# A change to a kernel

A Trainium2 kernel in raw Bass. Each change is traced through the code before it is run; then its result is given, and at the end why.

## The kernel

This version passes the check below. Parts that the changes do not touch are left out, as marked.

~~~python
import concourse.bass as bass
from concourse import mybir
from contextlib import ExitStack
def gnn_kernel(nc, x, adj, w0, b0, w3, b3, u3, c3, w4, b4, w5, b5, u5, c5, out):
    F32 = mybir.dt.float32
    F16 = mybir.dt.float16
    I32 = mybir.dt.int32
    ACT = mybir.ActivationFunctionType
    ALU = mybir.AluOpType
    BATCHES, NODES, D = x.shape
    P = 128
    BLOCKS = NODES // P
    HALF = NODES // 2
    HB = BLOCKS // 2
# ... lines 15 to 18 left out
    EPS = 1e-5
    K_A0, K_S1, K_S2, K_A1, K_S3, K_B1, K_S4 = range(7)
# ... lines 21 to 27 stand in the diff
    SIDES = (slice(0, 4, 3), slice(1, 3))
    SCALE16 = 1024.0
# ... lines 30 to 41 left out
    with ctx:
# ... lines 43 to 50 left out
        t_hi = sb("t_hi", [P, KS, HB, HALF], F16)
        t_lo = sb("t_lo", [P, KS, HB, HALF], F16)
# ... lines 53 to 58 left out
        ones = sb("ones", [P, P])
        block_max = sb("block_max", [P, BLOCKS])
        tops = sb("tops", [P, 2])
        top_diag = sb("top_diag", [P, 2, P])
        top = sb("top", [P, 2])
# ... lines 64 to 84 left out
        t2_rows = s16[:, :, :, :].rearrange("p s q n -> p (s q n)").bitcast(F32).rearrange(
            "p (b q k) -> p b q k", b=HB, k=HB)
        nx_hi = sb("nx_hi", [P, 8, HB, D], F16)
        nx_lo = sb("nx_lo", [P, 8, HB, D], F16)
        ny_hi = sb("ny_hi", [P, 8, HB, D], F16)
# ... lines 90 to 98 stand in the diff
        m_hi = sb("m_hi", [P, 4, HALF], F16)
        m_lo = sb("m_lo", [P, 4, HALF], F16)
        rh = sb("rh", [P, 4, HALF])
        m_sum = rh
# ... lines 103 to 108 stand in the diff
        rstd = two("rstd", [P, 2 * BLOCKS])
        var_eps = two("var_eps", [P, 2 * BLOCKS])
        newton = two("newton", [P, 2 * BLOCKS])
        shift = two("shift", [P, 2 * BLOCKS])
        ps_a, ps_b, ps_c = bank("ps_a"), bank("ps_b"), bank("ps_c")
# ... lines 114 to 117 left out
        L_BANK = {0: ps_v[0], 3: ps_v[1], 2: ps_u[0], 1: ps_u[1]}
        END_BANK = {0: ps_u[0], 3: ps_u[1], 2: ps_u[2], 1: ps_a}
# ... lines 120 to 125 stand in the diff
        b0_in = sem("b0_in")
        adj_in_done = [sem(f"adj_in_done{k}") for k in range(BLOCKS)]
# ... lines 128 to 130 left out
        top_ready = sem("top_ready")
# ... lines 132 to 135 left out
        wT_done = sem("wT_done")
        w_hi_done = sem("w_hi_done")
        w_lo_done = sem("w_lo_done")
        bias_done = sem("bias_done")
        adjT_done = sem("adjT_done")
        t_sum_done = sem("t_sum_done")
        t_hi_done = sem("t_hi_done")
        t_lo_done = sem("t_lo_done")
# ... lines 144 to 151 left out
        prod_done = sem("prod_done")
# ... lines 153 to 155 left out
        l0_done = sem("l0_done")
        end_done = sem("end_done")
        evac_done = sem("evac_done")
        m_hi_done = sem("m_hi_done")
# ... lines 160 to 166 left out
        n_hi_done = [sem(f"n_hi_done{layer}") for layer in range(2)]
        c_done = sem("c_done")
        m_lo_done = sem("m_lo_done")
# ... lines 170 to 177 left out
        x1_ready = sem("x1_ready")
# ... lines 179 to 181 left out
        n_sum_done = [sem(f"n_sum_done{layer}") for layer in range(2)]
        n_lo_done = [sem(f"n_lo_done{layer}") for layer in range(2)]
# ... lines 184 to 187 left out
        def quarter(t, q):
            return t[:, HB * q:HB * (q + 1), :]
        def flat(t):
            return t.rearrange("p b d -> p (b d)")
        def rows(t, b0_, k0):
# ... lines 193 to 200 stand in the diff
            layer(0, 0)
            layer(0, 1)
# ... lines 203 to 227 left out
            return ROUNDS * p + 2 + 2 * t + slot + (slot + 1 if t == END and not final(p) else 0)
        def g_layer(p, slot):
# ... lines 230 to 235 stand in the diff
        def sums_made(s):
            p, t, slot = step_of(s)
# ... lines 238 to 240 left out
        def moments(e, p, layer, slot):
# ... lines 242 to 244 left out
            def wait_apart(done):
                e.wait_ge(op, c + done)
                e.sem_inc(moment_asked, 1)
# ... lines 248 to 271 left out
                e.tensor_tensor(r[:, :], r[:, :], t[:, :], op=ALU.mult).then_inc(op, 1)
            e.wait_ge(op, c + MOMENT_OPS - 1)
# ... lines 274 to 282 stand in the diff
                if p > 1:
# ... lines 284 to 293 stand in the diff
        block = ctx.enter_context(nc.Block())
        @block.sync
        def _(sp):
            def batches(p, slot):
                return slice(4 * p + 2 * slot, 4 * p + 2 * slot + 2)
# ... lines 299 to 305 stand in the diff
                             x_dram[:, batches(p, slot), :]).then_inc(x_loaded[n % 4], 16)
            def store(p, slot):
                n = n_layer(p, slot)
                sp.wait_ge(out_ready, 2 * n + 2)
                sp.dma_start(out_dram[:, batches(p, slot), :],
                             xr[n % 4].rearrange("p (n b) d -> p n (b d)", n=2)
                             ).then_inc(stored[n % 4], 16)
            def turn(p, t, slot, g):
                s, e = n_step(p, t, slot), n_sum(p, t, slot)
                if t == 0 and slot == 0:
                    for k in range(2):
                        sp.wait_ge(first_in[1][k], 4 * 16 * (p + 1))
# ... lines 318 to 395 left out
        def _(pool):
# ... lines 397 to 401 left out
            def scale_weights():
# ... lines 403 to 422 left out
                for w, by, also in ((WZR, GATES, m_inv[:, :]), (WR, GATES, m_inv[:, :]), (WV, CAND, m_inv[:, :]),
                                    (UZR, GATES, 1.0 / SCALE16), (UV, CAND, 1.0 / SCALE16)):
                    last = nc.gpsimd.tensor_scalar(w_raw[:, w, :], w_raw[:, w, :], w_scale[:, by:by + 1], also,
# ... lines 426 to 437 left out
        def _(pe):
            pe.wait_ge(ident_done, 2)
            def transpose_rows(k, js=range(HB)):
                for j in js:
                    unit = HB * T_RANK[k] + j
# ... lines 443 to 449 stand in the diff
                    for i in range(HB):
                        last = nc.tensor.transpose(ps_adj[unit % len(ps_adj)][:, i * P:(i + 1) * P],
                                                   T_ROWS[k][:, j, :, i], ident[:, :])
# ... lines 453 to 458 stand in the diff
                last.then_inc(wT_done, 1)
            def block_product(k, a_hi, a_lo, js=range(HB)):
                opens, o = k in OPENS, P_BANK[k]
                for j in js:
                    for n, (a, b) in enumerate(((a_hi, t_hi), (a_hi, t_lo), (a_lo, t_hi))):
                        last = nc.tensor.matmul(o[:, :], a[:, PLACE[k], j, :], b[:, k, j, :],
                                                start=(opens and j == 0 and n == 0), stop=(j == HB - 1 and n == 2),
                                                skip_group_check=not opens)
# ... lines 467 to 473 stand in the diff
                elif k == K_S2:
                    pe.wait_ge(evac_done, 3 * g + 1)
                elif k == K_S3:
                    pe.wait_ge(evac_done, 3 * g + 2)
                elif k == K_B1:
# ... lines 479 to 484 stand in the diff
                n = n_layer(p, slot)
                if js[0] == 0:
                    bank_free(g_layer(p, slot), k)
                    pe.wait_ge(n_hi_done[0], split_count(n, k))
                    pe.wait_ge(n_lo_done[0], split_count(n, k))
                block_product(k, ny_hi, ny_lo, js)
            def rest_of_layer(p, slot):
                layer_product(p, slot, K_S1)
                layer_product(p, slot, K_S2)
                layer_product(p, slot, K_A1, range(HB // 2))
                layer_product(p, slot, K_S3)
                layer_product(p, slot, K_A1, range(HB // 2, HB))
                layer_product(p, slot, K_B1)
# ... lines 498 to 503 stand in the diff
                    pe.wait_ge(n_lo_done[1], split_count(n, k))
# ... lines 505 to 518 left out
            def r_product(g, q):
                pe.wait_ge(m_hi_done, 4 * g + POS[q] + 1)
                pe.wait_ge(m_lo_done, 4 * g + POS[q] + 1)
                product(U_BANK[q], WR, m_hi, m_lo, q, start=False).then_inc(r_done, 1)
            def z_product(s, q):
                pe.wait_ge(r_ready, 4 * s + POS[q] + 1)
                product(U_BANK[q], WZR, m_hi, m_lo, q, start=False, reopen=True).then_inc(z_done, 1)
            def v_product(s, q):
                if 4 * s + POS[q] >= 2:
                    pe.wait_ge(cand_ready, 4 * s + POS[q] - 1)
                product(V_BANK[q], WV, m_hi, m_lo, q, stop=False)
                pe.wait_ge(rh_hi_done, 4 * s + POS[q] + 1)
                pe.wait_ge(rh_lo_done, 4 * s + POS[q] + 1)
# ... lines 532 to 539 stand in the diff
                    nc.tensor.matmul(out_block, m_hi[:, q, c], w_hi[:, L0, :], start=True, stop=False)
# ... lines 541 to 584 stand in the diff
                    v_product(s, 2)
                    v_product(s, 1)
                    rest_of_layer(p, slot)
            def step(p, t, slot):
                g, s, before = g_step(p, t, slot), n_step(p, t, slot), layer_before(p, t, slot)
                step_product(p, t, slot, K_A0)
# ... lines 591 to 593 left out
                else:
# ... lines 595 to 600 stand in the diff
                step_product(p, t, slot, K_S2)
                step_product(p, t, slot, K_A1)
                step_product(p, t, slot, K_S3)
# ... lines 604 to 608 left out
                if before is not None:
                    pe.wait_ge(x1_ready, 4 * n_layer(*before) + 4)
# ... lines 611 to 634 left out
            for q in QUARTERS:
                pe.wait_ge(h_ready, 2 * s + 1 + POS[q] // 2)
                for k in range(HB):
                    last = nc.tensor.transpose(END_BANK[q][:, k * P:(k + 1) * P], h[1][:, q, k * P:(k + 1) * P],
                                               ident[:, :])
                last.then_inc(end_done, 1)
        @block.scalar
        def _(act):
            act.dma_start(w_raw[:, L0, :], w0).then_inc(w0_in, 16)
            nc.scalar.preload_act_table(ACT.Sigmoid)
            act.wait_ge(adj_in_done[HB - 1], 16)
            for n, w in enumerate((w3, w4, w5)):
                act.dma_start(w_in[:, 2 * n:2 * n + 2, :], w.rearrange("o (a c) -> o a c", a=2)
                              ).then_inc(weights_in, 16)
            for k, w in ((UZR, u3), (UV, u5)):
                act.dma_start(w_raw[:, k, :], w).then_inc(weights_in, 16)
# ... lines 651 to 661 stand in the diff
                act.wait_ge(w0_in, 16)
                nc.scalar.activation(w_hi[:, L0, :], w_raw[:, L0, :], ACT.Identity, scale=top_scale[:, 1:2]
                                     ).then_inc(w_hi_done, 1)
            def round_turned_weights():
                act.wait_ge(wT_done, 1)
                nc.scalar.activation(w_hi[:, 1:5, :].rearrange("p k d -> p (k d)"), ps_u[0][:, :], ACT.Copy)
                nc.scalar.activation(w_hi[:, 5, :], ps_u[1][:, 0:D], ACT.Copy).then_inc(w_hi_done, 1)
            def ysc_free(p, layer, slot):
                if layer == 0 and slot == 0 and p > 0:
                    act.wait_ge(n_lo_done[1], 4 * n_layer(p - 1, 1) + 4)
                elif layer == 0 and slot == 1:
                    act.wait_ge(n_lo_done[0], 4 * n_layer(p, 0) + 4)
# ... lines 674 to 677 left out
            def normalise(p, layer, slot, quarters=range(4)):
                n = n_layer(p, slot)
                act.wait_ge(moment_op[layer], MOMENT_OPS * (n + 1))
                if quarters[0] == 0:
                    ysc_free(p, layer, slot)
                source = xr[n % 4]
                for q in quarters:
                    for b in range(HB * q, HB * (q + 1)):
                        last = nc.scalar.activation(ysc[:, b, :], source[:, b, :], ACT.Relu,
                                                    bias=shift[slot][:, b:b + 1], scale=rstd[slot][:, b:b + 1])
                    last.then_inc(y_ready[layer], 1)
            def round_n(p, layer, slot, part):
                n, dest = n_layer(p, slot), (ny_hi, nx_hi)[layer]
                rows4 = ysc[:, :, :].rearrange("p (q b) d -> p q (b d)", q=4)
                dest8 = dest[:, :, :, :].rearrange("p k b d -> p k (b d)")
                if part < 2:
                    act.wait_ge(y_ready[layer], 4 * n + 2 * part + 2)
                else:
                    act.wait_ge(n_sum_done[layer], 4 * n + part + 1)
# ... lines 697 to 703 stand in the diff
                                     ).then_inc(h16_hi_done, 1)
            def round_s(p, t, slot, part):
                e = n_sum(p, t, slot)
                act.wait_ge(s_done, 4 * e + 2 * part + 2)
                for k in ((K_S1, K_S2), (K_S3, K_S4))[part]:
                    if e > 0:
                        act.wait_ge(turned_hi[k], 16 * e)
                nc.scalar.activation(s16_hi[:, 2 * part:2 * part + 2, :], state_sum[:, 2 * part:2 * part + 2, :],
                                     ACT.Copy).then_inc(s16_hi_done, 1)
            def evacuate(g, s, n, order=STEP_ORDER):
                k, q = ((K_A0, 0), (K_S2, 1), (K_S3, 3))[n]
# ... lines 715 to 725 stand in the diff
                    act.wait_ge(c_done, 3 * g + {0: 1, 3: 2, 1: 3}[q])
                    source = m_sum[:, q, :]
                nc.scalar.activation(m_hi[:, q, :], source, ACT.Copy, scale=M_SCALE).then_inc(m_hi_done, 1)
            def candidate(s, q):
                act.wait_ge(v_done, 4 * s + POS[q] + 1)
                nc.scalar.activation(cand[:, q, :], V_BANK[q][:, :], ACT.Tanh,
                                     bias=bias[:, BV:BV + 1], scale=w_inv[:, CAND:CAND + 1]).then_inc(cand_ready, 1)
            def sigmoid_r(s, q):
                act.wait_ge(r_done, 4 * s + POS[q] + 1)
                nc.scalar.activation(rh[:, q, :], U_BANK[q][:, :], ACT.Sigmoid, bias=bias[:, BR:BR + 1],
                                     scale=w_inv[:, GATES:GATES + 1]).then_inc(r_ready, 1)
            def sigmoid_z(s, q):
                act.wait_ge(z_done, 4 * s + POS[q] + 1)
# ... lines 739 to 743 left out
            def round_rh(s, q):
                act.wait_ge(rh_done, 4 * s + POS[q] + 1)
                nc.scalar.activation(rh_hi[:, q, :], rh[:, q, :], ACT.Copy).then_inc(rh_hi_done, 1)
            def layer(p, slot):
                g = g_layer(p, slot)
                if p == 0 and slot == 0:
                    normalise(0, 0, 0)
# ... lines 751 to 791 stand in the diff
                    s = n_step(p - 1, t, other)
# ... lines 793 to 795 left out
                    evacuate(g, s + 1, 0, LAYER_ORDER)
# ... lines 797 to 816 left out
            def step(p, t, slot):
# ... lines 818 to 902 left out
                if steps_ahead(p, t, slot, 3, 1):
                    round_n(p + 1, 0, 0, 3)
                if steps_ahead(p, t, slot, END, 1):
                    round_n(p + 1, 1, 0, 3)
# ... lines 907 to 912 stand in the diff
                candidate(s, q)
        @block.vector
        def _(dve):
            def block_top(b):
                dve.wait_ge(adj_in_done[b], 16)
                last = nc.vector.tensor_reduce(block_max[:, b:b + 1], adj_in[:, b, :], axis=mybir.AxisListType.X,
                                               op=ALU.max, apply_absolute_value=True)
                if b == BLOCKS - 1:
                    last.then_inc(top_op, 1)
            def top_factors():
# ... lines 923 to 929 left out
                dve.wait_ge(ident_done, 2)
# ... lines 931 to 939 stand in the diff
                                        ALU.mult, ALU.max).then_inc(top_op, 1)
# ... lines 941 to 947 left out
                nc.vector.tensor_scalar(l0_inv[:, :], top_inv[:, 0:1], 2.0 ** -M_EXP, top_inv[:, 1:2],
                                        ALU.mult, ALU.mult).then_inc(top_ready, 1)
            def sum_rows(k):
                if k == K_S1:
                    dve.wait_ge(adjT_done, HB)
                    nc.vector.tensor_sub(A11, A21, A11).then_inc(t_sum_done, 1)
                elif k == K_S2:
# ... lines 955 to 970 stand in the diff
                        ).then_inc(t_lo_done, 1)
            def sum_weights():
                dve.wait_ge(weights_in, 5 * 16)
                nc.vector.tensor_add(w_raw[:, WZR:WV + 1, :], w_in[:, 0:6:2, :], w_in[:, 1:6:2, :]
                                     ).then_inc(w_sum, 1)
                dve.wait_ge(w_sum, 1)
                nc.vector.tensor_sub(w_raw[:, WZR, :], w_raw[:, WZR, :], w_raw[:, WR, :]).then_inc(w_sum, 1)
                dve.wait_ge(w_sum, 2)
                nc.vector.tensor_reduce(w_max[:, :], w_raw[:, WZR:UV + 1, :], axis=mybir.AxisListType.X, op=ALU.max,
                                        apply_absolute_value=True).then_inc(w_maxed, 1)
# ... lines 981 to 985 left out
            def rest_weights():
                dve.wait_ge(w_hi_done, 1)
                nc.vector.scalar_tensor_tensor(out=w_lo[:, L0, :], in0=w_raw[:, L0, :], scalar=top_scale[:, 1:2],
                                               in1=w_hi[:, L0, :], op0=ALU.mult, op1=ALU.subtract
                                               ).then_inc(w_lo_done, 1)
# ... lines 991 to 995 left out
            def statistics0(p, slot):
                n = n_layer(p, slot)
                source = xr[n % 4]
                dve.wait_ge(x_loaded[n % 4], 16 * (n // 4 + 1))
                for b in range(2 * BLOCKS):
                    last = nc.vector.bn_stats(stats[slot][:, b, :], source[:, b, :])
                last.then_inc(stats_done[0], 1)
            def bias_x(p, slot):
                n = n_layer(p, slot)
                dve.wait_ge(b0_in, 16)
                dve.wait_ge(y_ready[0], 4 * n + 4)
                nc.vector.tensor_add(xr[n % 4], xr[n % 4], b0_rows[:, :].unsqueeze(1).to_broadcast([P, 2 * BLOCKS, D])
                                     ).then_inc(x_biased, 1)
            def layer_sum(p, slot):
                n = n_layer(p, slot)
                x1 = xr[n % 4]
                dve.wait_ge(x_biased, n + 1)
                def quarter_stats(q):
                    dve.wait_ge(x1_ready, 4 * n + POS[q] + 1)
                    for b in range(HB * q, HB * (q + 1)):
                        last = nc.vector.bn_stats(stats[slot][:, b, :], x1[:, b, :])
                    if POS[q] == 3:
                        last.then_inc(stats_done[1], 1)
                for k, q in enumerate(QUARTERS):
                    dve.wait_ge(l0_done, 4 * n + POS[q] + 1)
                    nc.vector.scalar_tensor_tensor(out=flat(quarter(x1, q)), in0=L_BANK[q][:, :], scalar=l0_inv[:, :],
                                                   in1=flat(quarter(x1, q)), op0=ALU.mult, op1=ALU.add
                                                   ).then_inc(x1_ready, 1)
                    if k > 0:
                        quarter_stats(QUARTERS[k - 1])
                quarter_stats(QUARTERS[3])
            def rest_n(p, layer, slot, part):
                n, hi, lo = n_layer(p, slot), (ny_hi, nx_hi)[layer], (ny_lo, nx_lo)[layer]
# ... lines 1029 to 1040 stand in the diff
                if 0 in parts:
                    dve.wait_ge(n_lo_done[layer], 4 * n + 2)
                    if layer == 0:
                        dve.wait_ge(y_ready[0], 4 * n + 4)
                    nc.vector.tensor_add(b1, b0_, b1).then_inc(done, 1)
                    nc.vector.tensor_sub(b0_, a0, b0_).then_inc(done, 1)
                if 1 in parts:
                    dve.wait_ge(done, 4 * n + 1)
                    nc.vector.tensor_sub(a0, b1, a0).then_inc(done, 1)
                    dve.wait_ge(done, 4 * n + 3)
                    nc.vector.tensor_sub(a1, a1, a0).then_inc(done, 1)
            def first_h(p, slot):
                for k in range(2):
                    part = (slice(None), slice(2 * k, 2 * k + 2), slice(None))
                    dve.wait_ge(first_in[slot][k], 4 * 16 * (p + 1))
                    nc.vector.tensor_add(h[slot][part], h16_hi[slot][part], h16_lo[slot][part]
                                         ).then_inc(h_first_done, 1)
            def sum_m(g, q, order=STEP_ORDER):
                k, bank_in, evac = {0: (K_A1, ps_b, 1), 3: (K_S3, ps_c, 3), 1: (K_S4, ps_c, 2)}[q]
                dve.wait_ge(evac_done, 3 * g + evac)
# ... lines 1061 to 1068 stand in the diff
                part = (slice(None), SIDES[side], slice(None))
                dve.wait_ge(cand_ready, 4 * s + 2 * side + 2)
                nc.vector.scalar_tensor_tensor(out=cand[part], in0=cand[part], scalar=SCALE16, in1=h[slot][part],
# ... lines 1072 to 1074 left out
                nc.vector.tensor_mul(cand[part], cand[part], z[part]).then_inc(zdiff_done, 1)
                dve.wait_ge(zdiff_done, 2 * s + side + 1)
                nc.vector.tensor_add(h[slot][part], h[slot][part], cand[part]).then_inc(h_ready, 1)
            def rest_h16(s, slot, side):
                part = (slice(None), SIDES[side], slice(None))
# ... lines 1080 to 1108 left out
            def output(p, slot, high, batch):
                n = n_layer(p, slot)
                x1 = xr[n % 4][:, BLOCKS * batch:BLOCKS * (batch + 1), :].rearrange("p b d -> p (b d)")
                part = (n16_hi if high else n16_lo)[slot][:, 2 * batch:2 * batch + 2, :, :].rearrange("p q b d -> p (q b d)")
                dve.wait_ge((end_hi_in if high else end_lo_in)[batch], 2 * 16 * (n + 1))
                if high:
                    dve.wait_ge(out_lo_ready, 2 * n + batch + 1)
                nc.vector.scalar_tensor_tensor(out=x1, in0=part, scalar=1.0 / SCALE16, in1=x1, op0=ALU.mult,
                                               op1=ALU.add).then_inc(out_ready if high else out_lo_ready, 1)
            def layer(p, slot):
                g = g_layer(p, slot)
                if p == 0 and slot == 0:
                    statistics0(0, 0)
                    for b in range(BLOCKS):
                        block_top(b)
# ... lines 1124 to 1172 stand in the diff
                    s, e = n_step(p - 1, t, other), n_sum(p - 1, t, other)
                    if slot == 1:
                        rest_n(p, 0, 1, 2)
# ... lines 1176 to 1198 left out
            def step(p, t, slot):
# ... lines 1200 to 1293 left out
                if p > 0 and t == 1 and slot == 0:
                    for high in (False, True):
                        for batch in range(2):
                            output(p - 1, 1, high, batch)
                if first0 and p == 0:
# ... lines 1299 to 1304 stand in the diff
            new_state(s, 1, 1)
            for q in QUARTERS:
                dve.wait_ge(end_done, POS[q] + 1)
# ... lines 1308 to 1328 left out
~~~

## The check

Each version is built for the chip and then run in the instruction-level simulator with its race detector on. The run must end, and the outputs must be finite and agree with the reference within bounds. A version can fail by a data race, a semaphore race, a deadlock, NaN or inf, wrong values, a read of memory that it has not written, or a refusal by the build. The simulator fills memory that was never written with NaN and refuses most reads of bytes that still belong to an earlier tile.

## Change 1, to the kernel above

~~~diff
--- before.py
+++ after.py
@@ -21,7 +21,9 @@
     KS = 7
     STEP_ORDER = (K_A0, K_S1, K_S2, K_A1, K_S3, K_B1, K_S4)
     LAYER_ORDER = (K_A0, K_S1, K_S2, K_S3, K_A1, K_B1, K_S4)
-    START_ORDER = (K_A0, K_A1, K_S1, K_S2, K_S3, K_B1, K_S4)
+    K_Y12 = KS
+    DIRECT = ((0, K_A0, K_A1), (2, K_A0, K_A1), (3, K_Y12, K_S4), (1, K_Y12, K_S4))
+    DIRECT_RANK = {0: 0, 2: 1, 3: 2, 1: 3}
     PLACE = {K_A0: 0, K_A1: 1, K_B1: 3, K_S2: 4, K_S4: 5, K_S3: 6, K_S1: 7}
     QUARTERS = (0, 3, 2, 1)
     POS = {0: 0, 3: 1, 2: 2, 1: 3}
@@ -90,9 +92,6 @@
         ny_lo = sb("ny_lo", [P, 8, HB, D], F16)
         n16_hi = [ny_hi[:, 4 * k:4 * k + 4, :, :] for k in range(2)]
         n16_lo = [ny_lo[:, 4 * k:4 * k + 4, :, :] for k in range(2)]
-        w_room = nx_hi[:, :, :, :].rearrange("p k b d -> p (k b d)").bitcast(F32)
-        w_raw = w_room[:, 0:6 * D].rearrange("p (k d) -> p k d", d=D)
-        w_in = w_room[:, 6 * D:12 * D].rearrange("p (k d) -> p k d", d=D)
         xr = [sb(f"xr{k}", [P, 2 * BLOCKS, D])[:, :, :] for k in range(3)]
         xr.append(area[:, 3, :, :].rearrange("p q n -> p (q n)").rearrange("p (b d) -> p b d", d=D))
         ysc = sb("ysc", [P, 2 * BLOCKS, D])
@@ -103,6 +102,8 @@
         cand = rh
         rh_hi = sb("rh_hi", [P, 4, HALF], F16)
         rh_lo = sb("rh_lo", [P, 4, HALF], F16)
+        w_raw, w_in = (half[:, :, :].rearrange("p q n -> p (q n)").bitcast(F32)[:, 0:6 * D].rearrange(
+            "p (k d) -> p k d", d=D) for half in (rh_hi, rh_lo))
         stats = two("stats", [P, 2 * BLOCKS, 6])
         mean = two("mean", [P, 2 * BLOCKS])
         gap = two("gap", [P, 2 * BLOCKS])
@@ -120,6 +121,8 @@
         ps_adj = ps_u + ps_v
         P_BANK = {K_A0: ps_a, K_S1: ps_c, K_S2: ps_a, K_A1: ps_b, K_S3: ps_a, K_B1: ps_a, K_S4: ps_c}
         OPENS = (K_A0, K_S1, K_A1)
+        def direct_bank(g, q):
+            return (ps_a, ps_b, ps_c)[(DIRECT_RANK[q] + g) % 3]
         w0_in = sem("w0_in")
         weights_in = sem("weights_in")
         biases_in = sem("biases_in")
@@ -193,8 +196,10 @@
             return t[:, b0_:b0_ + HB, :].rearrange("p b (q k) -> p b q k", k=BLOCKS)[:, :, :, k0:k0 + HB]
         A11, A12 = rows(adj_in, 0, 0), rows(adj_in, 0, HB)
         A21, A22 = rows(adj_in, HB, 0), rows(adj_in, HB, HB)
-        T_ROWS = {K_A0: A11, K_A1: A12, K_S4: A22, K_S1: A11, K_S2: t2_rows, K_S3: A21, K_B1: A12}
-        T_ORDER = (K_A0, K_A1, K_S4, K_S1, K_S2, K_S3, K_B1)
+        T_ROWS = {K_A0: A11, K_A1: A12, K_Y12: A21, K_S4: A22, K_S1: A11, K_S2: t2_rows, K_S3: A21, K_B1: A12}
+        T_ORDER = (K_A0, K_A1, K_Y12, K_S4, K_S1, K_S2, K_S3, K_B1)
+        T_PLACE = {k: k for k in range(KS)}
+        T_PLACE[K_Y12] = K_B1
         T_RANK = {k: n for n, k in enumerate(T_ORDER)}
         T_SUMMED = {K_S1: 1, K_S2: 2, K_S3: 3, K_B1: 4}
         def all_rounds(layer, step):
@@ -230,6 +235,8 @@
             return slot if p == 0 else ROUNDS * (p - 1) + 10 + 2 * slot
         def made(g, k, order=STEP_ORDER):
             return KS * g + order.index(k) + 1
+        def made_direct(g, q):
+            return KS * (g + 1) if DIRECT_RANK[q] == 3 else KS * g + DIRECT_RANK[q] + 1
         def step_of(s):
             p, rest = divmod(s, 2 * STEPS)
             return p, rest // 2, rest % 2
@@ -274,9 +281,7 @@
             e.tensor_tensor(shift[slot][:, :], mean[slot][:, :], r[:, :], op=ALU.mult).then_inc(op, 1)
         def n_place_free(e, p, layer, slot, part):
             ks = ((K_A0, K_A1), (K_B1,), (K_S1, K_S2), (K_S3, K_S4))[part]
-            if layer == 0 and slot == 1 and p == 0:
-                e.wait_ge(prod_done, max(made(0, k, START_ORDER) for k in ks))
-            elif layer == 0 and slot == 1:
+            if layer == 0 and slot == 1 and p > 0:
                 e.wait_ge(prod_done, max(made(g_layer(p, 0), k, LAYER_ORDER) for k in ks))
             elif layer == 0 and p > 0:
                 e.wait_ge(prod_done, KS * (g_layer(p - 1, 1) + 1))
@@ -284,10 +289,7 @@
                     e.wait_ge(out_ready, 4 * (p - 1))
             elif layer == 1 and slot == 0 and p > 0:
                 e.wait_ge(prod_done, max(made(g_step(p - 1, END, 1), k) for k in ks))
-            elif layer == 1 and slot == 0:
-                e.wait_ge(wT_done, 1)
-                e.wait_ge(w_lo_done, 1)
-            elif layer == 1:
+            elif layer == 1 and slot == 1:
                 e.wait_ge(prod_done, max(made(g_step(p, 0, 0), k) for k in ks))
                 if part < 2:
                     e.wait_ge(first_in[0][part], 4 * 16 * (p + 1))
@@ -299,7 +301,7 @@
             def load_x(p, slot):
                 n = n_layer(p, slot)
                 if n == 3:
-                    sp.wait_ge(t_lo_done, KS * HB)
+                    sp.wait_ge(t_lo_done, (KS + 1) * HB)
                 if n >= 4:
                     sp.wait_ge(stored[n % 4], 16 * (n // 4))
                 sp.dma_start(xr[n % 4].rearrange("p (n b) d -> p n (b d)", n=2),
@@ -443,7 +445,7 @@
                     if k in T_SUMMED:
                         pe.wait_ge(t_sum_done, T_SUMMED[k])
                     else:
-                        pe.wait_ge(adj_in_done[j + (HB if k == K_S4 else 0)], 16)
+                        pe.wait_ge(adj_in_done[j + (HB if k in (K_Y12, K_S4) else 0)], 16)
                     if unit >= len(ps_adj):
                         pe.wait_ge(t_hi_done, unit - len(ps_adj) + 1)
                         pe.wait_ge(t_lo_done, unit - len(ps_adj) + 1)
@@ -453,6 +455,7 @@
                     last.then_inc(adjT_done, 1)
             def transpose_weights():
                 pe.wait_ge(w_scaled, 1)
+                pe.wait_ge(t_lo_done, (KS + 1) * HB)
                 for k in range(1, 6):
                     last = nc.tensor.transpose(ps_u[k // 5][:, (k - 1) % 4 * D:((k - 1) % 4 + 1) * D],
                                                w_raw[:, k, :], ident[:, :])
@@ -467,7 +470,9 @@
                 if js[-1] == HB - 1:
                     last.then_inc(prod_done, 1)
             def bank_free(g, k):
-                if k == K_A0 and g > 0:
+                if k == K_A0 and g == 2:
+                    pe.wait_ge(m_lo_done, 4 * g)
+                elif k == K_A0 and g > 0:
                     pe.wait_ge(m_lo_done, 4 * (g - 1) + 1 + POS[2])
                 elif k == K_S1 and g > 0:
                     pe.wait_ge(c_done, 3 * g)
@@ -479,6 +484,24 @@
                     pe.wait_ge(evac_done, 3 * g + 3)
                 elif k == K_S4:
                     pe.wait_ge(c_done, 3 * g + 2)
+            def direct_product(g, q):
+                o = direct_bank(g, q)
+                if g == 0 and DIRECT_RANK[q] == 3:
+                    pe.wait_ge(m_lo_done, 1)
+                elif g == 1:
+                    pe.wait_ge(m_lo_done, DIRECT_RANK[q] + 2)
+                batch = q // 2
+                for half, k in enumerate(DIRECT[DIRECT_RANK[q]][1:]):
+                    pe.wait_ge(t_hi_done, HB * (T_RANK[k] + 1))
+                    pe.wait_ge(t_lo_done, HB * (T_RANK[k] + 1))
+                    pe.wait_ge(n_hi_done[0], 4 * g + 2 * batch + 2)
+                    pe.wait_ge(n_lo_done[0], 4 * g + 2 * batch + 2)
+                    for j in range(HB):
+                        for n, (a, b) in enumerate(((ny_hi, t_hi), (ny_hi, t_lo), (ny_lo, t_hi))):
+                            last = nc.tensor.matmul(o[:, :], a[:, 4 * g + q - q % 2 + half, j, :],
+                                                    b[:, T_PLACE[k], j, :], start=(half == 0 and j == 0 and n == 0),
+                                                    stop=(half == 1 and j == HB - 1 and n == 2))
+                last.then_inc(prod_done, KS - 3 if DIRECT_RANK[q] == 3 else 1)
             def split_count(n, k):
                 return 4 * n + {K_A0: 1, K_A1: 1, K_B1: 2, K_S1: 3, K_S2: 3, K_S3: 4, K_S4: 4}[k]
             def layer_product(p, slot, k, js=range(HB)):
@@ -498,6 +521,9 @@
                 layer_product(p, slot, K_S4)
             def step_product(p, t, slot, k):
                 bank_free(g_step(p, t, slot), k)
+                if p == 0 and t == 0 and slot == 0:
+                    pe.wait_ge(t_hi_done, HB * (T_RANK[k] + 1))
+                    pe.wait_ge(t_lo_done, HB * (T_RANK[k] + 1))
                 if t == 0:
                     n = n_layer(p, slot)
                     pe.wait_ge(n_hi_done[1], split_count(n, k))
@@ -532,8 +558,8 @@
                 product(V_BANK[q], UV, rh_hi, rh_lo, q, start=False).then_inc(v_done, 1)
             def layer_out(p, slot, q):
                 g, n = g_layer(p, slot), n_layer(p, slot)
-                pe.wait_ge(m_hi_done, 4 * g + POS[q] + 1)
-                pe.wait_ge(m_lo_done, 4 * g + POS[q] + 1)
+                pe.wait_ge(m_hi_done, 4 * g + (4 if p == 0 else POS[q] + 1))
+                pe.wait_ge(m_lo_done, 4 * g + (4 if p == 0 else POS[q] + 1))
                 for k in range(HB):
                     c = slice(k * P, (k + 1) * P)
                     out_block = L_BANK[q][:, k * D:(k + 1) * D]
@@ -541,44 +567,39 @@
                     nc.tensor.matmul(out_block, m_hi[:, q, c], w_lo[:, L0, :], start=False, stop=False)
                     last = nc.tensor.matmul(out_block, m_lo[:, q, c], w_hi[:, L0, :], start=False, stop=True)
                 last.then_inc(l0_done, 1)
-            def transposed(k):
-                pe.wait_ge(t_hi_done, HB * (T_RANK[k] + 1))
-                pe.wait_ge(t_lo_done, HB * (T_RANK[k] + 1))
             def layer(p, slot):
                 if p == 0 and slot == 0:
                     transpose_rows(K_A0)
                     transpose_rows(K_A1, range(1))
                     pe.wait_ge(top_op, 4)
-                    nc.tensor.matmul(ps_a[:, 0:2 * P], ones[:, :], top_diag[:, :, :].rearrange("p k n -> p (k n)"),
+                    nc.tensor.matmul(ps_c[:, 0:2 * P], ones[:, :], top_diag[:, :, :].rearrange("p k n -> p (k n)"),
                                      start=True, stop=True).then_inc(top_spread, 1)
                     transpose_rows(K_A1, range(1, HB))
+                    direct_product(0, 0)
+                    transpose_rows(K_Y12)
+                    pe.wait_ge(top_ready, 1)
+                    direct_product(0, 2)
                     transpose_rows(K_S4)
-                    transposed(K_A0)
-                    pe.wait_ge(top_ready, 1)
-                    layer_product(0, 0, K_A0)
+                    direct_product(0, 3)
                     transpose_rows(K_S1)
-                    transposed(K_A1)
-                    layer_product(0, 0, K_A1)
-                    transpose_rows(K_S2)
-                    transposed(K_S1)
-                    layer_product(0, 0, K_S1)
-                    transpose_rows(K_S3)
-                    transposed(K_S2)
-                    layer_product(0, 0, K_S2)
-                    transpose_rows(K_B1)
-                    transposed(K_S3)
-                    layer_product(0, 0, K_S3)
-                    transposed(K_B1)
-                    layer_product(0, 0, K_B1)
-                    layer_product(0, 0, K_S4)
-                    transpose_weights()
+                    direct_product(0, 1)
+                    transpose_rows(K_S2, range(2))
                 elif p == 0:
-                    layer_product(0, 1, K_A0)
-                    pe.wait_ge(w_hi_done, 2)
-                    pe.wait_ge(w_lo_done, 2)
+                    direct_product(1, 0)
+                    pe.wait_ge(w_hi_done, 1)
+                    pe.wait_ge(w_lo_done, 1)
+                    pe.wait_ge(t_hi_done, HB * (T_RANK[K_S1] + 1) + 2)
+                    pe.wait_ge(t_lo_done, HB * (T_RANK[K_S1] + 1) + 2)
                     for q in QUARTERS:
                         layer_out(0, 0, q)
-                    rest_of_layer(0, 1)
+                    direct_product(1, 2)
+                    direct_product(1, 3)
+                    pe.wait_ge(x1_ready, 4)
+                    transpose_rows(K_S2, range(2, HB))
+                    transpose_rows(K_S3)
+                    direct_product(1, 1)
+                    transpose_rows(K_B1)
+                    transpose_weights()
                 else:
                     s = n_step(p - 1, END, 0) if slot == 1 else n_step(p - 1, END - 1, 1)
                     layer_product(p, slot, K_A0)
@@ -595,6 +616,9 @@
                     if s > 0:
                         pe.wait_ge(cand_ready, 4 * s)
                         pe.wait_ge(z_ready, 4 * s)
+                    if p == 0 and t == 0:
+                        pe.wait_ge(w_hi_done, 2)
+                        pe.wait_ge(w_lo_done, 2)
                     for q in QUARTERS:
                         layer_out(*before, q)
                 step_product(p, t, slot, K_S1)
@@ -651,11 +675,13 @@
             for n, v in enumerate((b3, c3, b4, b5, c5)):
                 act.dma_start(bias_in[:, n:n + 1], v.rearrange("(d a) -> d a", a=1)).then_inc(biases_in, 16)
             act.dma_start(b0_rows[:, :], b0.partition_broadcast(P)).then_inc(b0_in, 16)
-            def round_rows(k):
-                for j in range(HB):
+            def round_rows(k, js=range(HB)):
+                for j in js:
                     unit = HB * T_RANK[k] + j
                     act.wait_ge(adjT_done, unit + 1)
-                    nc.scalar.activation(t_hi[:, k, :, j * P:(j + 1) * P],
+                    if k == K_B1 and j == 0:
+                        act.wait_ge(prod_done, 2 * KS)
+                    nc.scalar.activation(t_hi[:, T_PLACE[k], :, j * P:(j + 1) * P],
                                          ps_adj[unit % len(ps_adj)][:, :].rearrange("p (i q) -> p i q", q=P),
                                          ACT.Identity, scale=top_scale[:, 0:1]).then_inc(t_hi_done, 1)
             def round_weights():
@@ -697,7 +723,10 @@
                 n_place_free(act, p, layer, slot, part)
                 at = ((slice(0, 2), slice(0, 2)), (slice(3, 4), slice(3, 4)) if layer == 0 else
                       (slice(2, 4), slice(2, 4)), (slice(0, 4, 3), slice(4, 8, 3)), (slice(1, 3), slice(5, 7)))[part]
-                nc.scalar.activation(dest8[:, at[1], :], rows4[:, at[0], :], ACT.Copy).then_inc(n_hi_done[layer], 1)
+                if layer == 0 and p == 0:
+                    at = (slice(2 * part, 2 * part + 2), slice(4 * slot + 2 * part, 4 * slot + 2 * part + 2))
+                nc.scalar.activation(dest8[:, at[1], :], rows4[:, at[0], :], ACT.Copy
+                                     ).then_inc(n_hi_done[layer], 2 if layer == 0 and p == 0 else 1)
             def round_h(s, slot, side):
                 act.wait_ge(h_ready, 2 * s + side + 1)
                 nc.scalar.activation(h16_hi[slot][:, SIDES[side], :], h[slot][:, SIDES[side], :], ACT.Copy
@@ -715,11 +744,14 @@
                 act.wait_ge(prod_done, made(g, k, order))
                 if s > 0:
                     act.wait_ge(h_ready, 2 * (s - 1) + 1 + POS[q] // 2)
-                if g > 0:
+                if g > 2:
                     act.wait_ge(m_lo_done, 4 * (g - 1) + POS[q] + 1)
                 nc.scalar.activation(m_sum[:, q, :], ps_a[:, :], ACT.Copy).then_inc(evac_done, 1)
             def round_m(g, q, order=STEP_ORDER):
-                if q == 2:
+                if g < 2:
+                    act.wait_ge(prod_done, made_direct(g, q))
+                    source = direct_bank(g, q)[:, :]
+                elif q == 2:
                     act.wait_ge(prod_done, made(g, K_B1, order))
                     source = ps_a[:, :]
                 else:
@@ -751,41 +783,36 @@
                     act.wait_ge(top_ready, 1)
                     round_rows(K_A0)
                     round_n(0, 0, 0, 0)
+                    round_rows(K_A1)
                     round_n(0, 0, 0, 1)
-                    round_rows(K_A1)
+                    round_rows(K_Y12)
                     round_rows(K_S4)
-                    round_n(0, 0, 0, 2)
-                    round_n(0, 0, 0, 3)
                     round_weights()
+                    round_m(g, 0)
+                    normalise(0, 0, 1, range(2))
+                    round_m(g, 2)
+                    round_n(0, 0, 1, 0)
                     round_rows(K_S1)
-                    evacuate(g, 0, 0, START_ORDER)
-                    round_rows(K_S2)
+                    normalise(0, 0, 1, range(2, 4))
+                    round_m(g, 3)
+                    round_n(0, 0, 1, 1)
+                    round_m(g, 1)
+                elif p == 0:
+                    round_m(g, 0)
+                    for j in range(HB):
+                        round_rows(K_S2, [j])
+                        if j == 1:
+                            round_m(g, 2)
+                            round_m(g, 3)
+                            normalise(0, 1, 0, range(2))
                     round_rows(K_S3)
-                    evacuate(g, 0, 1, START_ORDER)
+                    normalise(0, 1, 0, range(2, 4))
+                    round_n(0, 1, 0, 0)
+                    round_m(g, 1)
+                    round_n(0, 1, 0, 1)
                     round_rows(K_B1)
-                    normalise(0, 0, 1)
-                    evacuate(g, 0, 2, START_ORDER)
-                    round_m(g, 0, START_ORDER)
-                    round_n(0, 0, 1, 0)
-                    round_m(g, 3, START_ORDER)
-                    round_m(g, 2, START_ORDER)
-                    round_n(0, 0, 1, 1)
-                    round_n(0, 0, 1, 2)
-                    round_m(g, 1, START_ORDER)
                     round_turned_weights()
-                    round_n(0, 0, 1, 3)
                     act.wait_ge(bias_done, 1)
-                elif p == 0:
-                    evacuate(g, 0, 0)
-                    evacuate(g, 0, 1, LAYER_ORDER)
-                    evacuate(g, 0, 2, LAYER_ORDER)
-                    round_m(g, 0, LAYER_ORDER)
-                    round_m(g, 3, LAYER_ORDER)
-                    normalise(0, 1, 0)
-                    round_n(0, 1, 0, 0)
-                    round_n(0, 1, 0, 1)
-                    round_m(g, 2, LAYER_ORDER)
-                    round_m(g, 1, LAYER_ORDER)
                     round_n(0, 1, 0, 2)
                 else:
                     t, other = (END, 0) if slot == 1 else (END - 1, 1)
@@ -907,6 +934,7 @@
                 if first0 and p == 0:
                     round_n(p, 1, 1, 0)
                     round_n(p, 1, 1, 1)
+            act.sem_inc(evac_done, 6)
             all_rounds(layer, step)
             s = n_step(GROUPS - 1, END, 1)
             for q in (3, 2, 1):
@@ -931,9 +959,8 @@
                 for k in range(2):
                     nc.vector.tensor_scalar(top_diag[:, k, :], ident[:, :], tops[:, k:k + 1], None, ALU.mult
                                             ).then_inc(top_op, 1)
-                sum_rows(K_S1)
                 dve.wait_ge(top_spread, 1)
-                nc.vector.tensor_reduce(top[:, :], ps_a[:, 0:2 * P].rearrange("p (k n) -> p k n", k=2),
+                nc.vector.tensor_reduce(top[:, :], ps_c[:, 0:2 * P].rearrange("p (k n) -> p k n", k=2),
                                         axis=mybir.AxisListType.X, op=ALU.max).then_inc(top_op, 1)
                 dve.wait_ge(top_op, 5)
                 nc.vector.tensor_scalar(top_exp[:, :], top[:, :].bitcast(I32), 1.0 / EXP_UNIT, LEAST_EXP,
@@ -955,16 +982,17 @@
                     dve.wait_ge(t_sum_done, 1)
                     nc.vector.tensor_sub(t2_rows, A22, A11).then_inc(t_sum_done, 1)
                 elif k == K_S3:
+                    dve.wait_ge(adjT_done, 3 * HB)
                     nc.vector.tensor_sub(A21, A22, A21).then_inc(t_sum_done, 1)
                 else:
                     dve.wait_ge(adjT_done, 2 * HB)
                     dve.wait_ge(t_sum_done, 2)
                     nc.vector.tensor_sub(A12, A12, t2_rows).then_inc(t_sum_done, 1)
-            def rest_rows(k):
-                for j in range(HB):
+            def rest_rows(k, js=range(HB)):
+                for j in js:
                     unit = HB * T_RANK[k] + j
                     dve.wait_ge(t_hi_done, unit + 1)
-                    part = (slice(None), k, slice(None), slice(j * P, (j + 1) * P))
+                    part = (slice(None), T_PLACE[k], slice(None), slice(j * P, (j + 1) * P))
                     nc.vector.scalar_tensor_tensor(
                         out=t_lo[part], in0=ps_adj[unit % len(ps_adj)][:, :].rearrange("p (i q) -> p i q", q=P),
                         scalar=top_scale[:, 0:1], in1=t_hi[part], op0=ALU.mult, op1=ALU.subtract
@@ -1029,12 +1057,14 @@
                 rows4 = ysc[:, :, :].rearrange("p (q b) d -> p q (b d)", q=4)
                 hi8 = hi[:, :, :, :].rearrange("p k b d -> p k (b d)")
                 lo8 = lo[:, :, :, :].rearrange("p k b d -> p k (b d)")
-                dve.wait_ge(n_hi_done[layer], 4 * n + part + 1)
+                dve.wait_ge(n_hi_done[layer], 4 * n + (2 * part + 2 if layer == 0 and p == 0 else part + 1))
                 n_place_free(dve, p, layer, slot, part)
                 at = ((slice(0, 2), slice(0, 2)), (slice(3, 4), slice(3, 4)) if layer == 0 else
                       (slice(2, 4), slice(2, 4)), (slice(0, 4, 3), slice(4, 8, 3)), (slice(1, 3), slice(5, 7)))[part]
+                if layer == 0 and p == 0:
+                    at = (slice(2 * part, 2 * part + 2), slice(4 * slot + 2 * part, 4 * slot + 2 * part + 2))
                 nc.vector.tensor_sub(lo8[:, at[1], :], rows4[:, at[0], :], hi8[:, at[1], :]
-                                     ).then_inc(n_lo_done[layer], 1)
+                                     ).then_inc(n_lo_done[layer], 2 if layer == 0 and p == 0 else 1)
             def sum_n(p, layer, slot, parts=range(2)):
                 n, done = n_layer(p, slot), n_sum_done[layer]
                 a0, a1, b0_, b1 = (flat(quarter(ysc, q)) for q in range(4))
@@ -1061,8 +1091,10 @@
                 dve.wait_ge(prod_done, made(g, k, order))
                 nc.vector.tensor_add(m_sum[:, q, :], bank_in[:, :], m_sum[:, q, :]).then_inc(c_done, 1)
             def rest_m(g, q):
-                dve.wait_ge(m_hi_done, 4 * g + POS[q] + 1)
+                dve.wait_ge(m_hi_done, 4 * g + (DIRECT_RANK if g < 2 else POS)[q] + 1)
                 source = ps_a[:, :] if q == 2 else m_sum[:, q, :]
+                if g < 2:
+                    source = direct_bank(g, q)[:, :]
                 nc.vector.scalar_tensor_tensor(out=m_lo[:, q, :], in0=source, scalar=M_SCALE, in1=m_hi[:, q, :],
                                                op0=ALU.mult, op1=ALU.subtract).then_inc(m_lo_done, 1)
             def new_state(s, slot, side):
@@ -1124,49 +1156,40 @@
                     top_factors()
                     rest_rows(K_A0)
                     rest_n(0, 0, 0, 0)
+                    rest_rows(K_A1)
                     rest_n(0, 0, 0, 1)
-                    rest_rows(K_A1)
-                    sum_n(0, 0, 0)
+                    statistics0(0, 1)
+                    rest_rows(K_Y12)
+                    rest_rows(K_S4)
+                    rest_weights()
+                    rest_m(g, 0)
+                    sum_rows(K_S1)
+                    rest_m(g, 2)
                     sum_rows(K_S2)
-                    rest_rows(K_S4)
-                    rest_n(0, 0, 0, 2)
-                    rest_n(0, 0, 0, 3)
                     rest_rows(K_S1)
-                    sum_rows(K_S3)
-                    statistics0(0, 1)
-                    rest_weights()
-                    rest_rows(K_S2)
-                    sum_rows(K_B1)
-                    rest_rows(K_S3)
-                    sum_weights()
-                    rest_rows(K_B1)
-                    sum_m(g, 0, START_ORDER)
-                    rest_m(g, 0)
-                    sum_m(g, 3, START_ORDER)
                     rest_n(0, 0, 1, 0)
                     rest_m(g, 3)
+                    rest_n(0, 0, 1, 1)
+                    bias_x(0, 0)
+                    rest_m(g, 1)
+                    sum_weights()
+                elif p == 0:
+                    rest_m(g, 0)
+                    rest_rows(K_S2, range(2))
+                    layer_sum(0, 0)
                     rest_m(g, 2)
-                    rest_n(0, 0, 1, 1)
-                    sum_n(0, 0, 1)
-                    sum_m(g, 1, START_ORDER)
-                    rest_n(0, 0, 1, 2)
+                    sum_rows(K_S3)
+                    rest_m(g, 3)
+                    sum_rows(K_B1)
+                    rest_rows(K_S2, range(2, HB))
+                    rest_rows(K_S3)
                     rest_m(g, 1)
+                    rest_n(0, 1, 0, 0)
+                    rest_n(0, 1, 0, 1)
+                    rest_rows(K_B1)
+                    sum_n(0, 1, 0)
                     sum_biases()
                     rest_turned_weights()
-                    rest_n(0, 0, 1, 3)
-                elif p == 0:
-                    bias_x(0, 0)
-                    layer_sum(0, 0)
-                    sum_m(g, 0, LAYER_ORDER)
-                    sum_m(g, 3, LAYER_ORDER)
-                    rest_m(g, 0)
-                    rest_m(g, 3)
-                    rest_n(0, 1, 0, 0)
-                    rest_n(0, 1, 0, 1)
-                    rest_m(g, 2)
-                    sum_m(g, 1, LAYER_ORDER)
-                    rest_m(g, 1)
-                    sum_n(0, 1, 0)
                     rest_n(0, 1, 0, 2)
                 else:
                     t, other = (END, 0) if slot == 1 else (END - 1, 1)
@@ -1299,6 +1322,7 @@
                     rest_n(p, 1, 1, 0)
                     rest_n(p, 1, 1, 1)
                     sum_n(p, 1, 1)
+            dve.sem_inc(c_done, 6)
             all_rounds(layer, step)
             s, n = n_step(GROUPS - 1, END, 1), n_layer(GROUPS - 1, 1)
             new_state(s, 1, 0)
~~~

### Trace

1. The hunks, in diff order.
   - Constants: `START_ORDER` goes; `K_Y12 = 7`, `DIRECT` and `DIRECT_RANK` (0, 2, 3, 1) come.
   - `w_raw`/`w_in` move from `nx_hi` to `rh_hi`/`rh_lo`.
   - `direct_bank` rotates over `ps_a, ps_b, ps_c`.
   - `T_ROWS`, `T_ORDER`: eight entries; `T_PLACE` puts `K_Y12` in slot `K_B1`.
   - `made_direct`; the `n_place_free` waits for p = 0 shrink; `load_x(n==3)` waits for 32.
   - PE: `transpose_weights` waits; `bank_free` at g = 2; `direct_product`; waits in `step_product` and `layer_out`; a new `layer` for p = 0.
   - ACT: `round_rows`, `round_n`, `evacuate`, `round_m`, `layer`, and `act.sem_inc(evac_done, 6)`.
   - DVE: the spread maximum in `ps_c`; `sum_rows`, `rest_rows`, `rest_n`, `rest_m`; a new `layer` for p = 0 that drops `sum_n(0, 0, 0)` and `sum_n(0, 0, 1)`; and `dve.sem_inc(c_done, 6)`.

2. Is the new weight room free? A quarter view of `rh_hi` holds 4*HALF fp16 values, seen as fp32, of which 6*D are taken. `w_raw` is written by the DMAs and the sums, scaled on Pool, read by the transposes. `rh_hi` under its own name is first written by `round_rh` in a step, behind `r_done` and so behind the PE transposes in program order. `w_in` is read by `sum_weights` before any `rh_lo` write. The old `wT_done` waits guarded `nx_hi`, which weights no longer use. Closed.

3. Do the transposed rows keep their order? With HB = 4 (HALF fits one bank), units run A0 0-3, A1 4-7, Y12 8-11, S4 12-15, S1 16-19, S2 20-23, S3 24-27, B1 28-31. The in-place `A21` write waits `adjT_done >= 12`, after the Y12 reads of A21; `A12` waits 8; `A11` waits 4. `t_sum_done` rises S1, S2, S3, B1, as `T_SUMMED` says. Slot `K_B1` is reused at unit 28 only after `prod_done >= 14`, when both direct groups have read it; DVE follows through `t_hi_done`. Closed.

4. Are the product banks free? Group 0 uses a, b, c, a; the last waits `m_lo_done >= 1`. Group 1 uses b, c, a, b with waits 2, 3, 4, 5. `rest_m` runs 0, 2, 3, 1 in both groups, so value 2 frees b, 3 frees c, 4 frees a, 5 frees b again. Each low part follows its `m_hi_done`. The spread matmul in `ps_c` ends before `top_ready`, which PE awaits before rank 2. At g = 2 `K_A0` waits 8. Closed.

5. Do `prod_done`, `evac_done` and `c_done` still add up? A direct group gives 1+1+1+4 = 7, and `made_direct` gives 1, 2, 3, 7, then 8, 9, 10, 14. Evacuations were 3 per group, so two absent groups are 6, matched by `sem_inc(evac_done, 6)`; `c_done` likewise. `n_hi_done[0]` and `n_lo_done[0]`: two parts of 2 make 4 per n, matching the `4 * n` bases of later groups. Closed for these five.

6. Which data does `layer_out(0, 0, 0)` read? PE issues `direct_product(1, 0)`, which takes `prod_done` to 8, and only then `layer_out`. ACT in slot 1 begins with `round_m(g, 0)`: `prod_done >= made_direct(1, 0)` = 8, then it writes `m_hi[:, 0, :]`. `layer_out` comes behind `pe.wait_ge(t_hi_done, HB * (T_RANK[K_S1] + 1) + 2)` = 22, and units 20 and 21 are rounded on ACT after that `round_m`. DVE does the same with `rest_m(g, 0)` before `rest_rows(K_S2, range(2))`, and PE waits `t_lo_done >= 22`. The Trainium skill's PSUM page states that the ScalarE and VectorE queues are strict FIFO. So quarter 0 of `m_hi`/`m_lo` holds slot 1's product when slot 0's layer output is formed. The accesses are ordered, but the first slot gets another batch's product: a wrong value, no race.

7. Quarters 2, 3, 1 of group 1 await 9, 10, 14, signalled after `layer_out` on PE; those reads are safe.

8. What of the counter that the removed `sum_n` fed? `sum_n` has `done = n_sum_done[layer]`; with `parts=range(2)` it increments four times: two in part 0, two in part 1. Before the change, `sum_n(0, 0, 0)` and `sum_n(0, 0, 1)` brought `n_sum_done[0]` to 8 before n = 2. Both calls are removed and replaced by nothing. The only `sem_inc` lines that the diff adds are on `evac_done` and `c_done`; no line of the diff adds to `n_sum_done[0]`. Layer 1 keeps `sum_n(0, 1, 0)`, so its counter holds.

9. Is the missing 8 ever awaited? n advances two per group, as `4 * p + 2 * slot` batches, `xr[n % 4]` and the n == 3 load indicate, so group p = 1, slot 0 has n = 2. There `sum_n` part 0 raises the counter from 0 to 2, then part 1 has `dve.wait_ge(done, 4 * n + 1)`, which is 9. Its remaining increments lie behind that wait on the same queue. ACT's `round_n(p + 1, 0, 0, 3)`, printed in `step`, waits `n_sum_done[0] >= 4*2 + 3 + 1 = 12`. Even if DVE ran on, n = 2 would yield 4. No schedule reaches 9 or 12.

10. Does a p = 1 exist? `round_n(p + 1, ...)` under `steps_ahead`, the `else` branch of `layer` that uses `p - 1`, and the load of n == 3 and n >= 4 all serve later groups. The batch count itself is left out, but these branches would be idle otherwise.

11. Does anything stop sooner in p = 0? PE's `direct_product(0, 3)` needs units up to 15 rounded and `n_hi_done[0] >= 4`; both precede `round_m(0, 3)` on ACT. Slot 1's moments have their statistics from `statistics0(0, 1)`. PE's `x1_ready >= 4` comes from `layer_sum(0, 0)`, which needs only `l0_done` and `x_biased`. `transpose_weights` awaits `t_lo_done` 32, reached by `rest_rows(K_B1)` before `rest_turned_weights`. The prologue proceeds.

12. Weighing: the stale quarter of step 6 is finite and ordered, and would be seen only in a comparison after the run. The missing eight counts of `n_sum_done[0]` stop DVE and then ACT and PE on entering the second group's layer 0, on every schedule. The run should therefore not end; the forecast is a deadlock, with wrong values behind it.

Verdict before the run: it deadlocks (chance of passing: 3 in 100).

### Result

The version deadlocked.

~~~text
DeadlockException: Deadlock detected!
simulate(): machine quiescent with 26 timeline(s) still parked — deadlock:
  core 0 I-12253: parked on SemWait { wait: SyncWait { sync_type: semaphore, id: 182, ant_name: Some("rh_done"), wait_mode: sem_ge_imm, wait_value: Some(31), wait_reg: None }, receive_overhead_ns: 8 }
  core 0 I-15636: parked on SemWait { wait: SyncWait { sync_type: semaphore, id: 192, ant_name: Some("n_sum_done0"), wait_mode: sem_ge_imm, wait_value: Some(9), wait_reg: None }, receive_overhead_ns: 7 }
  core 0 I-1803: parked on SemWait { wait: SyncWait { sync_type: semaphore, id: 191, ant_name: Some("stats_done1"), wait_mode: sem_ge_imm, wait_value: Some(3), wait_reg: None }, receive_overhead_ns: 35 }
[cut]
~~~

## Trying a fix

Steps 8 and 9 found it: I-15636 parks on `n_sum_done0` at 9, short of the eight counts. The message is cut. Step 6's stale `m_hi`/`m_lo` quarter would show next, so its writers must follow `layer_out(0, 0, 0)` without blocking units 20 and 21.

~~~diff
--- before.py
+++ after.py
@@ -799,8 +799,9 @@
                     round_m(g, 1)
                 elif p == 0:
-                    round_m(g, 0)
                     for j in range(HB):
                         round_rows(K_S2, [j])
                         if j == 1:
+                            act.wait_ge(l0_done, 1)
+                            round_m(g, 0)
                             round_m(g, 2)
                             round_m(g, 3)
@@ -1175,6 +1176,6 @@
                     sum_weights()
                 elif p == 0:
+                    rest_rows(K_S2, range(2))
                     rest_m(g, 0)
-                    rest_rows(K_S2, range(2))
                     layer_sum(0, 0)
                     rest_m(g, 2)
@@ -1324,4 +1325,5 @@
                     sum_n(p, 1, 1)
             dve.sem_inc(c_done, 6)
+            dve.sem_inc(n_sum_done[0], 8)
             all_rounds(layer, step)
             s, n = n_step(GROUPS - 1, END, 1), n_layer(GROUPS - 1, 1)
~~~

The counter starts at 8, so n = 2 passes 9 and ends at 12. `l0_done >= 1` orders the quarter 0 writes after their reads; DVE follows through `m_hi_done`. Units 20 and 21 are now rounded first on both queues, so PE reaches `layer_out` before ACT needs its signal, and no cycle forms. The remaining risk is a fault in left-out lines of the later groups, which the first run never reached; passing is likely. Chance of passing: 86 in 100.

The patched version passed the check.

The run confirms that the patched version ends with right values; it was not run on a chip. The patch cures the missing base. Its wait and moves for quarter 0 follow from the code, but no run tested them alone. They give up rounding slot 1's quarter 0 before units 20 and 21. The word "stale" in the try is false: that quarter would hold slot 1's newer product.

## Why change 1 failed

The rule comes from the code: `sum_n` waits count from `4 * n`, so the increments of omitted calls must be made up or the waits lowered to match. Before the change, `sum_n(0, 0, 0)` and `sum_n(0, 0, 1)` supplied the base of `n_sum_done[0]`. A chip would hang too, since the semaphore wait cannot be satisfied.

Quarter 0 of `m_hi` had its own protection: slot 1's rounding waited on `c_done`, whose sum needed the `K_A1` product that PE issues after `layer_out`.

The trace in hindsight. The forecast before the first run was right. Steps 8 and 9 decided it, and their 8, 2, 9 and 12 recount correctly.

Step 2 is false in "A quarter view of `rh_hi`": the view is taken of the whole tile. Step 12's "on entering the second group's layer 0" is likely too late for the place in the code: `rh_done` 31 belongs to s = 7, and ACT's `round_n(p + 1, 0, 0, 3)` for that layer stands in `step`, so the stop likely falls in the first group's steps. The DVE line that calls `sum_n` for n = 2 is left out. Its "stale quarter" is one overwritten too early.

The first result settles step 10's doubt. Step 2's `rh_lo` order rested on left-out lines.

Step 6's overwrite of quarter 0 holds by the code, though the failing run never ended and so its values were never compared. The patched version lacks it: `act.wait_ge(l0_done, 1)` guards `round_m(g, 0)`, and both engines handle units 20 and 21 first.

To carry over. When a change removes calls from a prologue whose later waits count from a base such as `4 * n`, total the increments of every semaphore those calls raised, and check that each one is made up or that the later waits are lowered to match. Makeup lines for some counters do not show that all are covered.
